# A change to a kernel

A Trainium2 kernel in raw Bass. Each change is traced through the code before it is run; then its result is given, and at the end why.

## The inputs

From the reference program:

~~~python
kernel_name = 'mk_conv_preact_d2_conv_nchw256_r4_79ef8e'
~~~

The reference program's inputs, by name, type and shape:

~~~text
x: float32 [8, 64, 16, 16]
L0_conv_Wq: float32 [64, 64]
L0_conv_Wk: float32 [64, 64]
L0_conv_Wv: float32 [64, 64]
L0_conv_off_w: float32 [144, 64, 3, 3]
L0_conv_off_b: float32 [144]
L0_conv_attn_w: float32 [72, 64, 3, 3]
L0_conv_attn_b: float32 [72]
L0_conv_Wo: float32 [64, 64]
L1_conv_p1_w: float32 [32, 64, 3, 3]
L1_conv_p1_b: float32 [32]
L1_conv_p2_w: float32 [32, 64, 3, 3]
L1_conv_p2_b: float32 [32]
L1_conv_p_w: float32 [64, 32, 3, 3]
L1_conv_p_gn_g: float32 [64]
L1_conv_p_gn_b: float32 [64]
L1_conv_c1_w: float32 [64, 64, 1, 1]
L1_conv_gn1_g: float32 [64]
L1_conv_gn1_b: float32 [64]
L1_conv_c2_w: float32 [64, 64, 3, 3]
L1_conv_c2_b: float32 [64]
~~~

## The kernel

This version passes the check below. Parts that the changes do not touch are left out, as marked.

~~~python
from contextlib import ExitStack
import numpy as np
import concourse.bass as bass
from concourse import mybir
ALU = mybir.AluOpType
ACT = mybir.ActivationFunctionType
F32 = mybir.dt.float32
F32R = mybir.dt.float32r
I32 = mybir.dt.int32
AX_X = mybir.AxisListType.X
N, C, H, W = 8, 64, 16, 16
HEADS, KS = 8, 3
K2 = KS * KS
HD = C // HEADS
CD = 32
P = 128
HALF = N // 2
DUO = 2
HW = H * W
PW = W + 2
NCH = 3 * K2 * HEADS
KHW = K2 * HEADS * W
EPS = 1e-5
LO_ROW = 32
STEP = 0.5 * (W - 1) * (2.0 / W)
CHUNKS = ((0, 2), (2, 4), (6, 4), (10, 4), (14, 2))
NC = len(CHUNKS)
XM = 4
# ... lines 29 to 35 stand in the diff
VW = W + 2 * PADX
FULL = 2 * (W - 1) + 1
DYS = (0, -1, 1, -2, 2)
STEPS_X = ((-2, 4), (-2, 4), (-2, 4), (-1, 2), (-1, 2))
BASES = (-2, -2, -2, -1, -1)
STEP0 = (0, 4, 8, 12, 14)
BASE0 = 16
CELLS = 21
GROUPS = ((0, 8, 2), (8, 16, 5))
APPLY = ((0,), (1,), (2,), (3, 4))
# ... lines 46 to 59 stand in the diff
C_RAMP = C_GD + P
C_ID = C_RAMP + 2 * W - 1
NCONST = C_ID + P
def shape_constants():
    c = np.zeros((P, NCONST), np.float32)
    i = np.arange(P)
    c[i, C_ID + i] = 1
    same_group = (i[:, None] % C) // 2 == (i[None, :] % C) // 2
    c[:, C_GB:C_GB + P] = 0.5 * (same_group & (i[:, None] // C == i[None, :] // C))
    c[:, C_GD:C_GD + P] = c[:, C_GB:C_GB + P] * np.where(i[:, None] == i[None, :], 1, -1)
    c[:, C_RAMP:C_RAMP + 2 * W - 1] = np.arange(1 - W, W)
    return c
def build(nc, x, consts, w_off, w_v, off_bias, w_o, w12, b12, wp, wc1, wc2, vecs, out):
    with ExitStack() as ctx:
        def sb(name, shape, dt=F32):
            return ctx.enter_context(nc.sbuf_tensor(name, shape, dt))
        def sem(name):
            return ctx.enter_context(nc.semaphore(name))
        cst = sb("cst", [P, NCONST])
        x_b = sb("x_b", [P, HALF, HW])
        w12_s = sb("w12_s", [P, K2, C])
        wc1_s = sb("wc1_s", [P, C])
        wc2_s = sb("wc2_s", [P, K2, C])
        wp_s = sb("wp_s", [P, K2, 2, C])
        w_v_s = sb("w_v_s", [P, C])
        bias_s = sb("bias_s", [P, NCH])
        bias_r = sb("bias_r", [P, NCH], F32R)
        ones_r = sb("ones_r", [P, P], F32R)
        u = sb("u", [P, 3 * K2, W, HEADS])
        mod = sb("mod", [P, K2, W, HEADS])
        dist = sb("dist", [P, 2 * CKM])
# ... lines 91 to 93 left out
        cell = sb("cell", [P, ND, CXM])
        vd = sb("vd", [P, ND, 2, VCOLS, C])
        part = sb("part", [P, PARTS, ND, CVM])
        comb_t = sb("comb_t", [P, W // 2, P])
        w_o_s = sb("w_o_s", [P, C])
        edge = sb("edge", [P, CKM])
        vmin = sb("vmin", [P, NC])
        vfar_sum = sb("vfar_sum", [P, NC])
        vflag = sb("vflag", [P, 2, NC])
        vtotal = sb("vtotal", [1, 1])
        vcount = sb("vcount", [1, 1], I32)
        ones = sb("ones", [P, 1])
        warm = sb("warm", [P, 1])
        pow_out = sb("pow_out", [P, 1])
        v, dv = vd[:, :, 0], vd[:, :, 1]
        lo_rows = slice(0, C)
        vfar = part[:, :, :, :].rearrange("p b d s -> p (b d s)")[:, 0:VW * C].rearrange("p (x c) -> p x c", c=C)
        fmove = sb("fmove", [P, 1])
        fcell = sb("fcell", [P, W * HEADS])
        hat_flat = hat[:, :, :, :].rearrange("p b d s -> p (b d s)")
        fdist = hat_flat[:, 0:2 * KHW].rearrange("p (a k q) -> p a k q", a=2, k=K2)
        fprod = hat_flat[:, 2 * KHW:3 * KHW].rearrange("p (k q) -> p k q", k=K2)
        fpart = hat_flat[:, 3 * KHW:3 * KHW + W * C].rearrange("p (x c) -> p x c", c=C)
        far_sum = prod[:, 0:W * C].rearrange("p (x c) -> p x c", c=C)
        far_t = prod[:, W * C:2 * W * C].rearrange("p (j q) -> p j q", q=P)
        vec_s = sb("vec_s", [P, 5])
        b12_s = sb("b12_s", [P, 1])
        bn = sb("bn", [P, NORMS, HALF, 6])
        mv = sb("mv", [P, NORMS, HALF, 2])
        sq = sb("sq", [P, NORMS, N])
        ab = sb("ab", [P, NORMS, 4, N])
# ... lines 125 to 141 stand in the diff
            "p (b r q) -> p b r q", b=2, r=2) for i in range(2))
        pooled = sb("pooled", [P, 2, PW, PW])
        c_aff = x_b
        pre = comb_t[:, :, :].rearrange("p j q -> p (j q)").rearrange("p (n q) -> p n q", q=HW)
        g2 = sb("g2", [P, HALF, PW, PW])
        u_flat = u[:, :, :, :].rearrange("p k x h -> p (k x h)")
        res, x1_b = (u_flat[:, i * HALF * HW:(i + 1) * HALF * HW].rearrange("p (n q) -> p n q", q=HW)
                     for i in range(2))
        psum = ctx.enter_context(nc.psum_tensor("bank", [P, 8, 512], F32))
        bank = [psum[:, i, :] for i in range(8)]
        comb_bank, cell_bank, y0_banks = bank[4], bank[5], bank[6:8]
        ld_x = [sem(f"ld_x{i}") for i in range(2)]
        ld_gb = sem("ld_gb")
        ld_cst = sem("ld_cst")
        pow_warm = sem("pow_warm")
        ld_w0 = [sem(f"ld_w0_{i}") for i in range(4)]
        ld_w12, ld_wp, ld_vec, ld_c = sem("ld_w12"), sem("ld_wp"), sem("ld_vec"), sem("ld_c")
        zeroed = sem("zeroed")
        bias_zero = sem("bias_zero")
        v_zero = sem("v_zero")
        w_high = sem("w_high")
        w_pair_ready = sem("w_pair_ready")
        w_split = sem("w_split")
        bias_high = sem("bias_high")
        bias_low = sem("bias_low")
        g_normed = sem("g_normed")
        g_shifted = sem("g_shifted")
        w_v_ready = sem("w_v_ready")
        g_high = sem("g_high")
        g_low = sem("g_low")
        g_copied = sem("g_copied")
# ... lines 173 to 184 left out
        moved = [[sem(f"moved{i}_{k}") for i in range(ND)] for k in range(2)]
# ... lines 186 to 232 left out
        v_dram = nc.dram_tensor("v_rows", [P + 2 * (H - 1) * N, W * C], F32, kind="Internal").ap()
# ... lines 234 to 236 left out
        lo, hi = slice(0, C), slice(C, P)
        def inner(tile, n0, n, part=slice(0, P)):
            return tile[part, n0:n0 + n, 1:H + 1, 1:W + 1]
        def rows_cols(ap):
            return ap.rearrange("p (y x) -> p y x", x=W)
        def group_stats(s):
            b, q = {G0: (7, 0), G_IN: (5, 0), G_IN + 1: (4, 0), G_C1: (2, HW), G_C1 + 1: (6, HW), G_P: (0, HW),
                    G_P + 1: (4, HW)}[s]
            return bank[b][:, q:q + 3 * HALF]
        def cell_blocks(c, g):
            q0, q1, _ = GROUPS[g]
            cols = (q1 - q0) * CHUNKS[c][1] * HEADS
            n = -(-cols // P)
            return n, cols // n, 2 * g, bank[(2, 3)[g]]
        def group_ps(c, g):
            q0, q1, _ = GROUPS[g]
            n = (q1 - q0) * CHUNKS[c][1] * HEADS
            return bank[3][:, 2 * P:2 * P + n] if g else cell_bank[:, 0:n]
        def cells_ps(c, i):
            cx = CHUNKS[c][1] * HEADS
# ... lines 257 to 259 left out
        def base_sums(c, engine, queue):
            cx = CHUNKS[c][1] * HEADS
            taps = prod[:, 0:K2 * CELLS * cx].rearrange("p (k s) -> p k s", k=K2)[:, :, BASE0 * cx:CELLS * cx]
# ... lines 263 to 275 left out
        def _(sp):
            for k in range(2):
                ns = slice(2 * k, 2 * k + 2)
                sp.dma_start(x_b[lo, ns, :], x_d[ns].rearrange("n c p -> c n p")).then_inc(ld_x[k], 16)
            sp.dma_start(cst[:, 0:C_RAMP], consts[:, 0:C_RAMP]).then_inc(ld_gb, 16)
            sp.dma_start(w_raw, w_off).then_inc(ld_w0[1], 16)
# ... lines 282 to 284 left out
            for rows in (lo, hi):
# ... lines 286 to 290 left out
            def row_parts(i):
                d = DYS[i] * N
                return (slice(0, P - d), slice(d, P)) if d > 0 else (slice(-d, P), slice(0, P + d))
            sp.wait_ge(v_zero, 2)
            sp.wait_ge(dv_zero, 1)
            for k, copied in enumerate((1, 4)):
                sp.wait_ge(v_ready, copied)
                sp.wait_ge(dv_ready, k + 1)
                for i in range(1, ND):
                    dst, src = row_parts(i)
                    at = BASES[i] - BASES[0]
                    xa, xb = max(PIECES[k], at), PIECES[k + 1]
                    sp.dma_start(vd[dst, i, :, xa - at:xb - at, :], vd[src, 0, :, xa:xb, :]).then_inc(moved[k][i], 16)
            for rows in (lo, hi):
                for b in range(2):
                    sp.dma_start(w12_s[rows, :, b * CD:(b + 1) * CD], w12[b]).then_inc(ld_w12, 16)
                sp.dma_start(wc1_s[rows, :], wc1).then_inc(ld_c, 16)
                sp.dma_start(wc2_s[rows, :, :], wc2).then_inc(ld_c, 16)
            sp.wait_ge(wp_zero, 1)
            for half in range(2):
                for k in range(2):
                    rows = slice(half * C + k * CD, half * C + (k + 1) * CD)
                    sp.dma_start(wp_s[rows, :, k, :], wp).then_inc(ld_wp, 16)
            sp.wait_ge(flag_sb, 1)
            count = sp.value_load(vcount[0:1, 0:1], min_val=0, max_val=2 * NC * P)
            with sp.If(count > 0):
                sp.wait_ge(far_row_done, 1)
                pad = (H - 1) * N
                flat = vfar[:, 0:W, :].rearrange("p x c -> p (x c)")
                sp.dma_start(v_dram[0:pad, :], flat[0:pad, :]).then_inc(far_v0, 16)
                sp.dma_start(v_dram[pad + P:, :], flat[0:pad, :]).then_inc(far_v0, 16)
                sp.dma_start(v_dram[pad:pad + P, :],
                             v[:, 0, 2:2 + W, :].rearrange("p x c -> p (x c)")).then_inc(far_v0, 16)
                sp.wait_ge(far_v0, 48)
                with sp.Fori(0, FULL) as k:
                    sp.wait_ge(far_row_done, k + 1)
                    sp.dma_start(vfar[:, PADX:PADX + W, :].rearrange("p x c -> p (x c)"),
                                 v_dram[bass.ds(k * N, P), :]).then_inc(far_v, 16)
            for n in range(0, HALF, 2):
                sp.wait_ge(res_ready, n + 1)
                for half, rows in enumerate((lo, hi)):
                    sp.dma_start(out_d[n, half], res[rows, n, :]).then_inc(stored, 16)
            sp.wait_ge(stored, 2 * 16 * HALF)
        @block.gpsimd
        def _(pool):
# ... lines 336 to 345 stand in the diff
            nc.gpsimd.tensor_tensor(pow_out[:, :], ones[:, :], half_pow[:, 0:1], ALU.pow).then_inc(pow_warm, 1)
            def rstd(s, cols):
                pool.wait_ge(var_ready, s + 1)
                nc.gpsimd.tensor_tensor(ab[:, s, 2, 0:cols], ab[:, s, 1, 0:cols], half_pow[:, 0:cols],
                                        ALU.pow).then_inc(rstd_ready, 1)
            rstd(G0, HALF)
            def borders_and_mask():
                pool.wait_ge(off_ps, NC)
                nc.gpsimd.memset(keep[:, :], 1.0).then_inc(keep_ready, 1)
                pool.wait_ge(keep_ready, 1)
                nc.gpsimd.memset(keep[:, :].rearrange("p (r i) -> p r i", i=W)[:, :, W - 1:W], 0.0)
                for padded in (g1, pooled, g2):
                    last = nc.gpsimd.memset(padded[:, :, :, :], 0.0)
                last.then_inc(borders, 1)
            pool.wait_ge(g_low, len(RANGES))
            nc.gpsimd.memset(wp_s[:, :, :, :], 0.0).then_inc(wp_zero, 1)
            pool.wait_ge(v_zero, 2)
            for k, copied in enumerate((1, 4)):
                xa, xb = PIECES[k], min(PIECES[k + 1], VCOLS - 1)
                pool.wait_ge(v_ready, copied)
                nc.gpsimd.tensor_tensor(dv[:, 0, xa:xb, :], v[:, 0, xa + 1:xb + 1, :], v[:, 0, xa:xb, :],
                                        ALU.subtract).then_inc(dv_ready, 1)
            for c in range(NC):
                pool.wait_ge(prod_ready, ND * (c + 1))
                if c:
                    pool.wait_ge(part_ready, ND * c)
                base_sums(c, nc.gpsimd, pool)
                if c == NC - 2:
                    borders_and_mask()
            for s in range(G_IN, NORMS):
                rstd(s, DUO)
        def image_parts(n, r):
            rows, m = (lo, hi)[n // HALF], n % HALF
            xa, xb = max(RANGES[r][0], 1), min(RANGES[r][1], W + 1)
            return (g_t[:, xa:xb, 1:H + 1, n].rearrange("p x y -> p y x"),
                    rows_cols(x_b[rows, m, :])[:, :, xa - 1:xb - 1],
                    ab[rows, G0, 2, m:m + 1], ab[rows, G0, 3, m:m + 1])
        @block.scalar
        def _(act):
            for k in range(2):
                ns = slice(2 * k, 2 * k + 2)
                act.dma_start(x_b[hi, ns, :], x_d[HALF:N][ns].rearrange("n c p -> c n p")).then_inc(ld_x[k], 16)
            act.wait_ge(zeroed, 1)
            nc.scalar.activation(warm[:, :], ones[:, :], ACT.Sigmoid)
            nc.scalar.activation(dv[:, 1:ND].rearrange("p d x c -> p d (x c)"),
                                 ones[:, :].unsqueeze(1).to_broadcast([P, ND - 1, VCOLS * C]), ACT.Copy,
                                 scale=0.0).then_inc(dv_zero, 1)
            act.wait_ge(ld_w0[2], 32)
# ... lines 394 to 404 stand in the diff
                for n in range(DVE_IMAGES[r], N):
                    to, image, scale, shift = image_parts(n, r)
                    nc.scalar.activation(to, image, ACT.Identity, bias=shift, scale=scale).then_inc(g_ready, 1)
            def copy_high(r):
                act.wait_ge(g_normed, r + 1)
                from_act = sum(N - n for n in DVE_IMAGES[0:r + 1])
# ... lines 411 to 418 stand in the diff
            copy_high(1)
            def copy_values(half):
                act.wait_ge(v_zero, 2)
                act.wait_ge(v_ps, half + 1)
                for b in range(2 * half, 2 * half + 2):
                    nc.scalar.activation(v[:, 0, 2 + 4 * b:2 + 4 * (b + 1), :],
                                         bank[4 + b][:, :].rearrange("p (x q) -> p x q", q=P)[:, :, 0:C],
                                         ACT.Copy).then_inc(v_ready, 1)
# ... lines 427 to 438 stand in the diff
                                                ACT.Copy)
                last.then_inc(u_ready, 1)
            def sizes(c):
                w = CHUNKS[c][1]
                return w, K2 * w * HEADS
            def functions(c, part, i):
                w, ck = sizes(c)
                return hat[:, c % 2, i, part * ck:(part + 1) * ck].rearrange("p (k x h) -> p k x h", x=w, h=HEADS)
            def displacement(c, part):
                x0, w = CHUNKS[c]
                return u[:, part * K2:(part + 1) * K2, x0:x0 + w, :]
            def sizes_and_modulation(c):
                x0, w = CHUNKS[c]
                xs = slice(x0, x0 + w)
                act.wait_ge(u_ready, c + 1)
                nc.scalar.activation(mod[:, :, xs, :], u[:, 2 * K2:, xs, :], ACT.Sigmoid).then_inc(mod_ready, 1)
                nc.scalar.activation(dist[:, 0:2 * K2 * w * HEADS].rearrange("p (k x h) -> p k x h", x=w, h=HEADS),
                                     u[:, 0:2 * K2, xs, :], ACT.Abs, scale=STEP).then_inc(dist_done, 1)
                if c >= 2:
                    act.wait_ge(prod_ready, ND * (c - 1))
            def row_distances(c):
                for i in range(1, ND):
                    nc.scalar.activation(functions(c, 1, i), displacement(c, 1), ACT.Abs, bias=-float(DYS[i]),
                                         scale=STEP).then_inc(dist_done, 1)
            def short_of(c):
                for i in range(1, ND):
                    nc.scalar.activation(functions(c, 0, i), displacement(c, 0), ACT.Relu, bias=float(i - 2),
                                         scale=-STEP).then_inc(dist_done, 1)
            def row_hats(c):
                _, ck = sizes(c)
# ... lines 469 to 472 left out
            def steps_x(c):
                _, ck = sizes(c)
# ... lines 475 to 479 left out
            def copy_sums(c, g):
# ... lines 481 to 484 left out
                nc.scalar.activation(cell_t[0:size, b0:b0 + n, :],
                                     bank_ps[0:size, 0:n * P].rearrange("p (b q) -> p b q", q=P),
                                     ACT.Copy).then_inc(cell_ts, 1)
            def evacuate(c):
                x0, w = CHUNKS[c]
                act.wait_ge(part_used, ND * (c + 1))
                nc.scalar.activation(comb_t[:, x0 // 2:(x0 + w) // 2, :],
                                     comb_bank[:, 0:w * C].rearrange("p (j q) -> p j q", q=P),
                                     ACT.Copy).then_inc(comb_ts, 1)
# ... lines 494 to 504 left out
            for c in range(NC):
                if c:
                    evacuate(c - 1)
                    if c + 1 < NC:
                        sizes_and_modulation(c + 1)
                copy_sums(c, 0)
                if c + 1 < NC:
                    row_distances(c + 1)
                copy_sums(c, 1)
                if c + 1 < NC:
# ... lines 515 to 517 left out
                if c + 2 < NC:
                    copy_offsets(c + 2)
            evacuate(NC - 1)
            def branches(g):
# ... lines 522 to 525 left out
                nc.scalar.activation(r12[:, 1], both[hi], ACT.Relu, bias=b12_s[hi, 0:1]).then_inc(r12_ready, 1)
                if g:
                    act.wait_ge(scanned, 2)
                nc.scalar.activation(r12[:, 0].rearrange("p r (x y) -> p r y x", y=H),
                                     both[lo].rearrange("p r (y x) -> p r y x", x=W), ACT.Relu,
                                     bias=b12_s[lo, 0:1]).then_inc(r12_ready, 1)
# ... lines 532 to 552 left out
            for n in range(1, HALF, 2):
                act.wait_ge(res_ready, n + 1)
                for half, rows in enumerate((lo, hi)):
                    act.dma_start(out_d[n, half], res[rows, n, :]).then_inc(stored, 16)
        @block.vector
        def _(ve):
# ... lines 559 to 565 left out
            def norm_stats(s, views, loads=()):
                cols = len(views)
                for n, view in enumerate(views):
# ... lines 569 to 594 left out
            def far_displacements():
                def wait(n):
                    ve.wait_ge(far, n)
                def run(base, steps):
                    for j, ins in enumerate(steps):
# ... lines 600 to 603 left out
                ux = u[:, 0:K2, :, :].rearrange("p k x h -> p k (x h)")
                uy = u[:, K2:2 * K2, :, :].rearrange("p k x h -> p k (x h)")
                m = mod[:, :, :, :].rearrange("p k x h -> p k (x h)")
                def hat_steps(a, src, i):
                    t = fdist[:, a]
                    ramp = cst[:, bass.ds(C_RAMP + i, 1)]
                    return [lambda: nc.vector.tensor_copy(fmove[:, :], ramp),
                            lambda: nc.vector.tensor_scalar(t, src, STEP, fmove[:, 0:1], ALU.mult, ALU.subtract),
# ... lines 612 to 616 left out
                def cell_steps(i):
                    return hat_steps(0, ux, i) + [
# ... lines 619 to 621 left out
                        lambda: nc.vector.tensor_tensor(
                            fpart.rearrange("p x (h e) -> p (x h) e", e=HD),
                            vfar[:, bass.ds(i, W), :].rearrange("p x (h e) -> p (x h) e", e=HD),
                            fcell[:, :].unsqueeze(2).to_broadcast([P, W * HEADS, HD]), ALU.mult),
# ... lines 626 to 628 left out
                ve.wait_ge(part_used, ND * NC)
# ... lines 630 to 640 left out
                for b in range(2):
                    last = nc.vector.tensor_copy(far_t[:, b * W // 4:(b + 1) * W // 4, :],
                                                 bank[b][:, :].rearrange("p (j q) -> p j q", q=P))
                last.then_inc(far_ts, 1)
                ve.wait_ge(far_y, 1)
                for par in range(2):
                    add_input(par, 0, CHUNKS[-1][0] // 2).then_inc(far_added, 1)
                ve.wait_ge(far_added, 2)
            def add_input(par, j0, j1):
                def columns(t):
                    return t[:, :, :].rearrange("p n (y j a) -> p a j y n", a=2, j=W // 2)[:, par, j0:j1]
                return nc.vector.tensor_tensor(columns(x1), y0_banks[par][:, :].rearrange(
                    "p (j y n) -> p j y n", y=H, n=HALF)[:, j0:j1], columns(x_b), ALU.add)
            def residual(c):
                x0, w = CHUNKS[c]
                ve.wait_ge(y0_ps, c + 1)
                for par in range(2):
                    last = add_input(par, x0 // 2, (x0 + w) // 2)
                return last
            nc.vector.memset(g_t[:, :, :, :], 0.0).then_inc(g_zero, 1)
            norm_stats(G0, [x_b[:, n, :] for n in range(HALF)], ld_x)
            group_variance(G0, HALF)
            row = slice(LO_ROW, LO_ROW + 1)
            ve.wait_ge(bias_high, 1)
            nc.vector.tensor_tensor(bias_r[row, :], bias_s[row, :], bias_r[row, :].bitcast(F32),
                                    ALU.subtract).then_inc(bias_low, 1)
            ve.wait_ge(ld_w0[0], 32)
            ve.wait_ge(zeroed, 2)
            nc.vector.tensor_copy(w_v_pair[lo, :], w_v_s[lo, :])
            link(nc.vector.tensor_copy(w_v_cross[:, :], w_v_s[:, :]))
            nc.vector.tensor_tensor(w_v_cross[hi, :], w_v_s[hi, :], w_v_cross[hi, :].bitcast(F32),
                                    ALU.subtract).then_inc(w_v_ready, 1)
            affine(G0, HALF)
            ve.wait_ge(norm_ready, 1)
            ve.wait_ge(g_zero, 1)
            from_act = 0
            for r, (xa, xb) in enumerate(RANGES):
                for n in range(DVE_IMAGES[r]):
                    to, image, scale, shift = image_parts(n, r)
                    last = nc.vector.tensor_scalar(to, image, scale, shift, ALU.mult, ALU.add)
                last.then_inc(g_normed, 1)
                from_act += N - DVE_IMAGES[r]
                ve.wait_ge(g_normed, r + 1)
                if from_act:
                    ve.wait_ge(g_ready, from_act)
                nc.vector.tensor_copy(g_pair[lo, xa:xb], g_t[:, xa:xb]).then_inc(g_high, 1)
                ve.wait_ge(g_high, r + 1)
                nc.vector.tensor_tensor(g_cross[lo, xa:xb], g_t[:, xa:xb], g_pair[lo, xa:xb].bitcast(F32),
                                        ALU.subtract).then_inc(g_low, 1)
# ... lines 690 to 697 stand in the diff
                cx = w * HEADS
                ck = K2 * cx
                cv = w * C
                cells = prod[:, 0:K2 * CELLS * cx].rearrange("p (k q s) -> p q k s", k=K2, s=cx)
                bases = slice(BASE0, BASE0 + ND)
                def product(i):
                    at, n = STEPS_X[i]
                    base = cells[:, BASE0 + i:BASE0 + i + 1]
                    return nc.vector.tensor_tensor(
                        cells[:, STEP0[i]:STEP0[i] + n],
                        hat[:, c % 2, at + 3:at + 3 + n, 0:ck].rearrange("p d (k s) -> p d k s", s=cx),
                        base.to_broadcast([P, n, K2, cx]), ALU.mult)
                def weighted(to, kind, i, xa, n, stride, weights):
                    v0 = vd[:, i, kind, xa:xa + w, :]
                    moved_by = bass.AP(v0.tensor, v0.offset, [v0.ap[0], [stride, n], [HD, cx], [1, HD]])
                    return nc.vector.tensor_tensor(to.rearrange("p d (q e) -> p d q e", e=HD), moved_by,
                                                   weights.unsqueeze(3).to_broadcast([P, n, cx, HD]), ALU.mult)
                def next_part():
                    n = applied[0]
                    applied[0] += 1
                    if n >= PARTS:
                        ve.wait_ge(part_used, n - PARTS + 1)
                    return part[:, n % PARTS, :, 0:cv]
                def apply_bases():
                    to = next_part()
                    ve.wait_ge(base_steps, 4 * (c + 1))
                    last = weighted(to, 0, 0, x0, ND, 2 * VCOLS * C, cell[:, :, 0:cx])
                    last.then_inc(part_ready, 1)
                def apply_steps(rows):
                    to = next_part()
                    d = 0
                    for i in rows:
# ... lines 730 to 736 left out
                        last = weighted(to[:, d:d + n], 1, i, x0 + at + 2 - BASES[i] + BASES[0], n, C,
# ... lines 738 to 744 left out
                made_bases = tick(nc.vector.tensor_tensor(
                    cells[:, bases], hat[:, c % 2, :, ck:2 * ck].rearrange("p d (k s) -> p d k s", s=cx),
                    mod[:, :, x0:x0 + w, :].rearrange("p k x h -> p k (x h)").unsqueeze(1).to_broadcast(
                        [P, ND, K2, cx]), ALU.mult))
# ... lines 749 to 755 left out
                if c == NC - 1:
                    ve.wait_ge(prod_ready, ND * NC)
                    window_test()
                for m, rows in enumerate(APPLY):
# ... lines 760 to 762 left out
                if c == NC - 1:
                    ve.wait_ge(flag_ps, 1)
                    link(nc.vector.tensor_reduce(vtotal[:, :], bank[1][0:1, 0:2 * NC], AX_X, ALU.add))
                    nc.vector.tensor_copy(vcount[:, :], vtotal[:, :]).then_inc(flag_sb, 1)
                apply_bases()
            def window_test():
                ve.wait_ge(far_test, NC)
                nc.vector.tensor_scalar(vflag[:, 0, :], vmin[:, :], 0.0, None, ALU.is_le)
                nc.vector.tensor_scalar(vflag[:, 1, :], vfar_sum[:, :], 0.0, None, ALU.is_gt).then_inc(flag_in, 1)
            for c in range(NC):
                chunk(c)
            ve.wait_ge(flag_sb, 1)
            count = ve.value_load(vcount[0:1, 0:1], min_val=0, max_val=2 * NC * P)
            with ve.If(count > 0):
                far_displacements()
            residual(NC - 1).then_inc(x1_ready, 1)
            def x1_stats(g):
                norm_stats(G_IN + g, [x1[:, DUO * g + j, :] for j in range(DUO)])
            def first_input(g):
                s = G_IN + g
                ve.wait_ge(rstd_ready, s + 1)
                for j in range(DUO):
                    n = DUO * g + j
                    nc.vector.tensor_scalar(inner(g1, n, 1)[:, 0], rows_cols(x1[:, n, :]), ab[:, s, 0, j:j + 1],
                                            ab[:, s, 2, j:j + 1], ALU.subtract, ALU.mult).then_inc(g1_ready, 1)
# ... lines 788 to 800 left out
            def reverse(ap):
                n = ap.ap[-1][1]
                return bass.AP(ap.tensor, ap.offset + n - 1, [ap.ap[0], [-1, n]])
            def pools(g):
                for k, b in enumerate((1, 0)):
# ... lines 806 to 811 left out
                for r, rows in enumerate((lo, hi)):
                    nc.vector.tensor_tensor(pooled[rows, g, 1:H + 1, 1:W + 1],
                                            maxima[:, 0, r].rearrange("p (x y) -> p y x", y=H),
# ... lines 815 to 854 left out
            ve.wait_ge(x1_b_ready, 1)
            results(0)
            results(1)
        @block.tensor
        def _(pe):
            ident = cst[:, C_ID:C_ID + P]
            def group_mean(s, cols=DUO):
                pe.wait_ge(stats_in, s + 1)
                stat = group_stats(s)
                nc.tensor.matmul(stat[:, 0:2 * cols], cst[:, C_GB:C_GB + P],
                                 mv[:, s, 0:cols, :].rearrange("p n t -> p (n t)"), start=True, stop=True)
                nc.tensor.matmul(stat[:, 2 * cols:3 * cols], cst[:, C_GD:C_GD + P], mv[:, s, 0:cols, 0], start=True,
                                 stop=True).then_inc(stats_ps, 1)
            def keep_warm(n, ps):
                for _ in range(n):
                    nc.tensor.matmul(ps.rearrange("p (a q) -> p a q", q=P), ones_r[:, :],
                                     ones_r[:, :].unsqueeze(1).to_broadcast([P, 4, P]), start=True, stop=True)
            pe.wait_ge(zeroed, 2)
            keep_warm(WARM_LOAD, bank[0][:, :])
            pe.wait_ge(ld_gb, 16)
            group_mean(G0, HALF)
            keep_warm(WARM_START, bank[0][:, :])
            def values(half):
                pe.wait_ge(w_v_ready, 1)
                for ready in (g_low, g_copied, g_shifted):
                    pe.wait_ge(ready, len(RANGES) - 1 + half)
                for x in range(half * W // 2, (half + 1) * W // 2):
                    for src, w in ((g_pair, w_v_pair), (g_cross, w_v_cross)):
                        last = nc.tensor.matmul(bank[4 + x // 4][:, (x % 4) * P:(x % 4 + 1) * P].rearrange(
                            "p (a c) -> p a c", c=C), src[:, x + 1, 1:H + 1, :].rearrange("p y n -> p (y n)"),
# ... lines 885 to 924 stand in the diff
                cx = CHUNKS[c][1] * HEADS
                pe.wait_ge(prod_ready, ND * c + rows)
                for b in range(n):
                    for t in range(K2):
                        at = (t * CELLS + q0) * cx + b * size
                        last = nc.tensor.matmul(out_ps[0:size, b * P:(b + 1) * P], prod[:, at:at + size], ident,
                                                start=(b == 0 and t == 0), stop=(b == n - 1 and t == K2 - 1),
                                                is_transpose=True)
                last.then_inc(tap_ps, 1)
            def cells_back(c, g):
                n, size, b0, _ = cell_blocks(c, g)
                pe.wait_ge(cell_ts, len(GROUPS) * c + g + 1)
                out_ps = group_ps(c, g)
                for b in range(n):
                    last = nc.tensor.transpose(out_ps[:, b * size:(b + 1) * size], cell_t[0:size, b0 + b, :],
                                               cst[0:size, C_ID:C_ID + size])
                last.then_inc(cell_ps, 1)
            def row_sum(c, m):
                w, nd = CHUNKS[c][1], TERMS[m]
                n = ND * c + m
                pe.wait_ge(part_ready, n + 1)
                for d in range(nd):
                    for j in range(w // 2):
                        last = nc.tensor.matmul(comb_bank[:, j * P:(j + 1) * P], part[:, n % PARTS, d, j * P:(j + 1) * P], ident,
                                                start=(m == 0 and d == 0 and j == 0),
                                                stop=(m == ND - 1 and d == nd - 1 and j == w // 2 - 1),
                                                is_transpose=True)
                last.then_inc(part_used, 1)
            def project(out_banks, src, j0, j1, done):
                for par in range(2):
                    rows = slice(par * C, (par + 1) * C)
                    for half in range(2):
                        last = nc.tensor.matmul(
                            out_banks[par][half * C:(half + 1) * C, j0 * C:j1 * C], w_o_s[rows, :],
                            src[rows, j0:j1, :].rearrange("p j (y n) -> p j y n", n=N)[
                                :, :, :, half * HALF:(half + 1) * HALF], start=True, stop=True)
                last.then_inc(done, 1)
            def y0(c):
                x0, w = CHUNKS[c]
                pe.wait_ge(comb_ts, c + 1)
# ... lines 965 to 984 stand in the diff
                tap_sum(c, 0)
                if c:
                    y0(c - 1)
                cells_back(c, 0)
                tap_sum(c, 1)
                cells_back(c, 1)
                if c == NC - 1:
                    pe.wait_ge(flag_in, 1)
                    nc.tensor.matmul(bank[1][0:1, 0:2 * NC], ones[:, :],
# ... lines 994 to 1001 stand in the diff
                    row_sum(c, m)
            y0(NC - 1)
            with pe.If(count > 0):
                pe.wait_ge(far_ts, 1)
                for j in range(W // 2):
                    last = nc.tensor.transpose(bank[j // 4][:, (j % 4) * P:(j % 4 + 1) * P],
                                               far_sum[:, 2 * j:2 * j + 2, :].rearrange("p x c -> p (x c)"), ident)
                last.then_inc(far_tp, 1)
                pe.wait_ge(far_ts, 2)
                project(y0_banks, far_t, 0, W // 2, far_y)
            keep_warm(WARM_IN[0], bank[0][:, :])
            group_mean(G_IN)
            keep_warm(WARM_IN[1], bank[0][:, :])
            group_mean(G_IN + 1)
            keep_warm(WARM_IN[2], bank[0][:, :])
            def image(ap):
                return ap.rearrange("p (y x) -> p y x", x=W)
            def window(tile, rows, n, t):
                ky, kx = t // KS, t % KS
                return tile[rows, n, ky:ky + H, kx:kx + W]
            def branch_conv(g, between):
                for t in range(K2):
                    if t in between:
                        group_mean(between[t])
                    for r, rows in enumerate((lo, hi)):
                        for b in range(2):
                            for k in range(2):
                                cols = slice(b * C + k * CD, b * C + (k + 1) * CD)
                                last = nc.tensor.matmul(image(bank[R12_BANK[g] + r][cols, 0:HW]),
                                                        w12_s[rows, t, b * CD:(b + 1) * CD],
                                                        window(g1, rows, DUO * g + k, t),
                                                        start=(t == 0), stop=(t == K2 - 1))
                last.then_inc(r12_ps, 1)
            def skip_conv(g):
                for r, rows in enumerate((lo, hi)):
                    for k in range(2):
                        last = nc.tensor.matmul(image(bank[C1_BANK[g] + r][k * C:(k + 1) * C, 0:HW]), wc1_s[rows, :],
                                                window(g1, rows, DUO * g + k, K2 // 2), start=True, stop=True)
                last.then_inc(c_ps, 1)
            def pool_conv(g, between):
                pe.wait_ge(pooled_ready, 2 * (g + 1))
                for t in range(K2):
                    if t in between:
                        group_mean(between[t])
                    for r, rows in enumerate((lo, hi)):
                        for k in range(2):
                            last = nc.tensor.matmul(image(bank[P_BANK[g] + r][k * C:(k + 1) * C, 0:HW]),
                                                    wp_s[rows, t, k, :], window(pooled, rows, g, t),
                                                    start=(t == 0), stop=(t == K2 - 1))
                last.then_inc(p_ps, 1)
            def out_conv(g, between):
                pe.wait_ge(g2_ready, g + 1)
                pe.wait_ge(g2_half, g + 1)
                for t in range(K2):
                    if t in between:
                        group_mean(between[t])
                    for k, rows in enumerate((lo, hi)):
                        for r in range(2):
                            last = nc.tensor.matmul(image(bank[OUT_BANK[g] + k][r * C:(r + 1) * C, 0:HW]),
                                                    wc2_s[rows, t, :], window(g2, rows, DUO * g + r, t),
                                                    start=(t == 0), stop=(t == K2 - 1))
# ... lines 1063 to 1075 left out
def kernel(**inputs):
# ... lines 1077 to 1083 left out
    def by_tap(off, attn):
        off = off.reshape((HEADS, K2, 2) + off.shape[1:])
        attn = attn.reshape((1, HEADS, K2) + attn.shape[1:])
        both = _np.concatenate([_np.moveaxis(off, 2, 0), attn])
        return _np.swapaxes(both, 1, 2).reshape((NCH,) + attn.shape[3:])
    w = by_tap(l0["off_w"], l0["attn_w"]).transpose(1, 2, 3, 0)
    w_off = w.reshape(C, K2, NCH)
    taps = lambda t: t.transpose(1, 2, 3, 0).reshape(t.shape[1], K2, t.shape[0])
    twice = lambda t: _np.concatenate([t, t])
    arrays = {
        "x": a["x"], "consts": shape_constants(), "w_off": w_off, "w_v": l0["Wv"].T,
        "off_bias": by_tap(l0["off_b"], l0["attn_b"]).reshape(1, NCH),
# ... lines 1096 to 1107 left out
    args.append(nc.dram_tensor("out_0", (N, C, H, W), F32, kind="ExternalOutput").ap())
    build(nc, *args)
    return _run(nc, [feed], core_ids=[0]).results[0]["out_0"]
~~~

## The check

Each version is built for the chip and then run in the instruction-level simulator with its race detector on. The run must end, and the outputs must be finite and agree with the reference within bounds. A version can fail by a data race, a semaphore race, a deadlock, NaN or inf, wrong values, a read of memory that it has not written, or a refusal by the build. The simulator fills memory that was never written with NaN and refuses most reads of bytes that still belong to an earlier tile.

## Change 1, to the kernel above

~~~diff
--- before.py
+++ after.py
@@ -29,7 +29,7 @@
 CKM = K2 * XM * HEADS
 CXM = XM * HEADS
 CVM = XM * C
-CONV_BANKS = ((1,), (0, 1), (0, 1), (0, 1), (0,))
+CONV_BANKS = ((2,), (0, 1), (0, 1), (0, 1), (0,))
 WIN = 2
 ND = 2 * WIN + 1
 PADX = W - 1
@@ -46,14 +46,14 @@
 TERMS = (4, 4, 4, 4, 5)
 VCOLS = W + 3
 PIECES = (0, 5, VCOLS)
-RANGES = ((0, 5), (5, 10), (10, PW))
+RANGES = ((0, 4), (4, 9), (9, PW))
 DVE_IMAGES = (N, N // 2, N)
-LOW_TAPS = (0, 5, K2)
-BEFORE = (0, 1, 2, 0, 0)
-BETWEEN = (3, 2, 2, 0, 0)
+LOW_TAPS = (0, 2, KS)
+BEFORE = (0, 0, 1, 0, 0)
+BETWEEN = ((0, 2), (0,), (0,), (), ())
 WARM_LOAD, WARM_START, WARM_CHUNK = 11, 26, (0, 0, 0, 16, 10)
 WARM_IN = (5, 4, 0)
-PARTS = 3
+PARTS = 5
 G0, G_IN, G_C1, G_P, NORMS = 0, 1, 3, 5, 7
 C_GB = 0
 C_GD = C_GB + P
@@ -125,17 +125,20 @@
         half_pow = sb("half_pow", [P, N])
         x1 = sb("x1", [P, HALF, HW])
         neg_b = sb("neg_b", [P, 1])
+        g_t = part[0:C, :, :, :].rearrange("p b d s -> p (b d s)")[:, 0:PW * PW * N].rearrange(
+            "p (x y n) -> p x y n", x=PW, y=PW)
         w_raw = prod[0:C, 0:K2 * NCH].rearrange("p (t q) -> p t q", q=NCH)
+        w_first = w_raw[:, KS - 1, :]
+        w_turned = bass.AP(w_first.tensor, w_first.offset, [w_first.ap[0], [KS * NCH, KS], [-NCH, KS], [1, NCH]])
         with ExitStack() as conv_scope:
             def conv_sb(name, shape, dt=F32R):
                 return conv_scope.enter_context(nc.sbuf_tensor(name, shape, dt))
-            g_t = conv_sb("g_t", [C, PW, PW, N], F32)
             g_pair = conv_sb("g_pair", [P, PW, PW, N])
             g_cross = conv_sb("g_cross", [P, PW, PW, N])
-            w_pair = conv_sb("w_pair", [P, 2 * KS, NCH])
+            w_pair = conv_sb("w_pair", [P, 2, KS, NCH])
             w_v_pair = conv_sb("w_v_pair", [P, C])
             w_v_cross = conv_sb("w_v_cross", [P, C])
-            w_cross = conv_sb("w_cross", [P, K2, NCH])
+            w_cross = conv_sb("w_cross", [P, KS, KS, NCH])
         g1 = sb("g1", [P, HALF, PW, PW])
         keep = sb("keep", [C, DUO * HW])
         r12, maxima = (v[lo_rows, i].rearrange("p x c -> p (x c)")[:, 0:HALF * HW].rearrange(
@@ -336,10 +339,10 @@
             nc.gpsimd.memset(ones[:, :], 1.0).then_inc(zeroed, 1)
             nc.gpsimd.memset(bias_s[:, :], 0.0).then_inc(bias_zero, 1)
             nc.gpsimd.memset(half_pow[:, :], -0.5)
-            nc.gpsimd.memset(g_pair[:, PW - 1, :, :].bitcast(F32), 0.0)
+            nc.gpsimd.memset(g_pair[:, :, PW - 1, :].bitcast(F32), 0.0)
             nc.gpsimd.memset(ones_r[:, :].bitcast(F32), 1.0)
             nc.gpsimd.memset(w_v_pair[:, :].bitcast(F32), 0.0)
-            nc.gpsimd.memset(w_pair[:, 1::2, :].bitcast(F32), 0.0).then_inc(zeroed, 1)
+            nc.gpsimd.memset(w_pair[:, 1, :, :].bitcast(F32), 0.0).then_inc(zeroed, 1)
             nc.gpsimd.memset(dv[:, 0, VCOLS - 1, :], 0.0).then_inc(v_zero, 1)
             nc.gpsimd.memset(v, 0.0).then_inc(v_zero, 1)
             pool.wait_ge(zeroed, 2)
@@ -394,11 +397,9 @@
             nc.scalar.activation(bias_r[:, :], bias_s[:, :], ACT.Copy).then_inc(bias_high, 1)
             act.wait_ge(ld_w0[1], 16)
             act.wait_ge(zeroed, 2)
-            nc.scalar.activation(w_pair[hi, 0::2, :], w_raw[:, 1::KS, :], ACT.Copy).then_inc(w_pair_ready, 1)
-            nc.scalar.activation(w_pair[lo, :, :].rearrange("p (y s) q -> p y s q", s=2),
-                                 w_raw.rearrange("p (y x) q -> p y x q", x=KS)[:, :, 0::2, :],
-                                 ACT.Copy).then_inc(w_pair_ready, 1)
-            nc.scalar.activation(w_cross[lo, :, :], w_raw, ACT.Copy).then_inc(w_high, 1)
+            nc.scalar.activation(w_pair[hi, 0], w_turned[:, 1], ACT.Copy).then_inc(w_pair_ready, 1)
+            nc.scalar.activation(w_pair[lo], w_turned[:, 0::2], ACT.Copy).then_inc(w_pair_ready, 1)
+            nc.scalar.activation(w_cross[lo], w_turned, ACT.Copy).then_inc(w_high, 1)
             def normalised(r):
                 act.wait_ge(g_zero, 1)
                 act.wait_ge(norm_ready, 1)
@@ -411,8 +412,7 @@
                 if from_act:
                     act.wait_ge(g_ready, from_act)
                 xa, xb = RANGES[r]
-                xl = max(xa, 1)
-                nc.scalar.activation(g_pair[hi, xl - 1:xb - 1], g_t[:, xl:xb], ACT.Copy).then_inc(g_shifted, 1)
+                nc.scalar.activation(g_pair[hi, xa:xb, 0:PW - 1], g_t[:, xa:xb, 1:PW], ACT.Copy).then_inc(g_shifted, 1)
                 nc.scalar.activation(g_cross[hi, xa:xb], g_t[:, xa:xb], ACT.Copy).then_inc(g_copied, 1)
             copy_high(0)
             normalised(1)
@@ -427,12 +427,7 @@
             def copy_offsets(c):
                 x0 = CHUNKS[c][0]
                 act.wait_ge(off_ps, c + 1)
-                if c == 0:
-                    for j in range(2):
-                        last = nc.scalar.activation(u[:, :, x0 + j, :],
-                                                    bank[1 + j][:, j * NCH:(j + 1) * NCH].rearrange(
-                                                        "p (k h) -> p k h", h=HEADS), ACT.Copy)
-                for b, k in enumerate(CONV_BANKS[c] if c else ()):
+                for b, k in enumerate(CONV_BANKS[c]):
                     xa = x0 + 2 * b
                     last = nc.scalar.activation(u[:, :, xa:xa + 2, :].rearrange("p k x h -> p x k h"),
                                                 bank[k][:, 0:2 * NCH].rearrange("p (x k h) -> p x k h", x=2, h=HEADS),
@@ -690,8 +685,8 @@
                 if r == 0:
                     ve.wait_ge(w_high, 1)
                     for t0, t1 in zip(LOW_TAPS, LOW_TAPS[1:]):
-                        nc.vector.tensor_tensor(w_cross[hi, t0:t1, :], w_raw[:, t0:t1, :],
-                                                w_cross[lo, t0:t1, :].bitcast(F32), ALU.subtract).then_inc(w_split, 1)
+                        nc.vector.tensor_tensor(w_cross[hi, t0:t1], w_turned[:, t0:t1],
+                                                w_cross[lo, t0:t1].bitcast(F32), ALU.subtract).then_inc(w_split, 1)
             applied = [0]
             def chunk(c):
                 x0, w = CHUNKS[c]
@@ -885,40 +880,44 @@
                             w[:, :].unsqueeze(1).to_broadcast([P, 2, C]), start=(src is g_pair),
                             stop=(src is g_cross))
                 last.then_inc(v_ps, 1)
-            def column_ps(c, j):
-                if c == 0:
-                    return bank[1 + j][:, j * NCH:(j + 1) * NCH]
-                return bank[CONV_BANKS[c][j // 2]][:, (j % 2) * NCH:(j % 2 + 1) * NCH]
             def ranges_for(x):
-                return 1 + sum(xb <= min(x + KS, PW - 1) for _, xb in RANGES)
-            def pair_taps(c, j):
-                x = CHUNKS[c][0] + j
+                return 1 + sum(xb <= min(x, PW - 1) for _, xb in RANGES)
+            def fed_by(c, b):
+                x, ps = CHUNKS[c][0] + 2 * b, bank[CONV_BANKS[c][b]]
+                columns = ((1, ps[:, 0:2 * NCH], slice(1, KS)), (2, ps[:, 0:2 * NCH], slice(0, 2)),
+                           (0, ps[:, 0:NCH], slice(KS - 1, KS)), (3, ps[:, NCH:2 * NCH], slice(0, 1)))
+                return [(x + xi, to, kx) for xi, to, kx in columns if 0 < x + xi < PW - 1]
+            def column_rows(tile, x, ky):
+                return tile[:, x, ky:ky + H, :].rearrange("p y n -> p (y n)")
+            def pair_taps(c, b):
                 for ready in (g_high, g_shifted):
-                    pe.wait_ge(ready, ranges_for(x))
-                if c and j == (2 if c == 1 else 0):
+                    pe.wait_ge(ready, ranges_for(CHUNKS[c][0] + 2 * b + KS))
+                if c and b == 0:
                     pe.wait_ge(u_ready, c)
-                for t in range(2 * KS):
-                    ky, single = t // 2, t % 2
-                    nc.tensor.matmul(column_ps(c, j), g_pair[:, x + 2 * single, ky:ky + H, :].rearrange("p y n -> p (y n)"),
-                                     w_pair[:, t, :], start=(t == 0), stop=False)
-            def cross_taps(c, j):
-                x = CHUNKS[c][0] + j
+                for i, (x, to, kx) in enumerate(fed_by(c, b)):
+                    for t in range(2):
+                        nc.tensor.matmul(to, column_rows(g_pair, x, 2 * t),
+                                         w_pair[:, t, kx].rearrange("p k q -> p (k q)"), start=(i == 0 and t == 0),
+                                         stop=False)
+            def cross_taps(c, b):
                 for ready in (g_low, g_copied):
-                    pe.wait_ge(ready, ranges_for(x))
-                for t in range(K2):
-                    ky, kx = t // KS, t % KS
-                    if c == 0 and t in LOW_TAPS:
-                        pe.wait_ge(w_split, LOW_TAPS.index(t) + 1)
-                    nc.tensor.matmul(column_ps(c, j), g_cross[:, x + kx, ky:ky + H, :].rearrange("p y n -> p (y n)"),
-                                     w_cross[:, t, :], start=False, stop=False)
+                    pe.wait_ge(ready, ranges_for(CHUNKS[c][0] + 2 * b + KS))
+                for ky in range(KS):
+                    if c == 0 and ky in LOW_TAPS:
+                        pe.wait_ge(w_split, LOW_TAPS.index(ky) + 1)
+                    for x, to, kx in fed_by(c, b):
+                        nc.tensor.matmul(to, column_rows(g_cross, x, ky),
+                                         w_cross[:, ky, kx].rearrange("p k q -> p (k q)"), start=False, stop=False)
                 if c == 0:
                     pe.wait_ge(bias_low, 1)
-                last = nc.tensor.matmul(column_ps(c, j), ones_r[:, :], bias_r[:, :], start=False, stop=True)
-                if j == CHUNKS[c][1] - 1:
+                last = nc.tensor.matmul(bank[CONV_BANKS[c][b]][:, 0:2 * NCH].rearrange("p (x q) -> p x q", x=2),
+                                        ones_r[:, :], bias_r[:, :].unsqueeze(1).to_broadcast([P, 2, NCH]),
+                                        start=False, stop=True)
+                if b == len(CONV_BANKS[c]) - 1:
                     last.then_inc(off_ps, 1)
-            def conv_column(c, j):
-                pair_taps(c, j)
-                cross_taps(c, j)
+            def conv_pair(c, b):
+                pair_taps(c, b)
+                cross_taps(c, b)
             def tap_sum(c, g):
                 q0, _, rows = GROUPS[g]
                 n, size, _, out_ps = cell_blocks(c, g)
@@ -965,20 +964,16 @@
                 project(y0_banks, comb_t, x0 // 2, (x0 + w) // 2, y0_ps)
             pe.wait_ge(w_pair_ready, 2)
             pe.wait_ge(ld_cst, 16)
-            for j in range(CHUNKS[0][1]):
-                pair_taps(0, j)
-            for j in range(CHUNKS[0][1]):
-                cross_taps(0, j)
+            conv_pair(0, 0)
             for half in range(2):
-                for j in range(2 * half, 2 * half + 2):
-                    conv_column(1, j)
+                conv_pair(1, half)
                 values(half)
             pe.wait_ge(v_ready, 4)
             pe.wait_ge(ld_w0[3], 16)
-            pending = [(c, j) for c in range(2, NC) for j in range(CHUNKS[c][1])]
+            pending = [(c, b) for c in range(2, NC) for b in range(len(CONV_BANKS[c]))]
             for c in range(NC):
                 for k in range(BEFORE[c]):
-                    conv_column(*pending.pop(0))
+                    conv_pair(*pending.pop(0))
                 if WARM_CHUNK[c]:
                     pe.wait_ge(u_ready, NC)
                     keep_warm(WARM_CHUNK[c], bank[0][:, :])
@@ -994,8 +989,8 @@
                                      vflag[:, :, :].rearrange("p a c -> p (a c)"), start=True,
                                      stop=True).then_inc(flag_ps, 1)
                 for m in range(ND):
-                    if m < BETWEEN[c]:
-                        conv_column(*pending.pop(0))
+                    if m in BETWEEN[c]:
+                        conv_pair(*pending.pop(0))
                     if c == NC - 1 and m == ND - 1:
                         pe.wait_ge(flag_sb, 1)
                         count = pe.value_load(vcount[0:1, 0:1], min_val=0, max_val=2 * NC * P)
~~~

### Trace

**Step 1. The diff, hunk by hunk.**
- Constants: chunk 0 convolves into bank 2 instead of bank 1 (old code: banks 1 and 2). `RANGES`, `LOW_TAPS`, `BEFORE`, `BETWEEN` change; `PARTS` goes from 3 to 5.
- Buffers: `g_t` becomes a view of `part`; `w_turned` is a reversed view of `w_raw`; `w_pair` is [P,2,3,216], `w_cross` is [P,3,3,216].
- Pool: zeroes y row 17 of `g_pair`, and `w_pair[:, 1]`.
- ACT: weight copies read `w_turned`; `g_pair[hi]` is shifted in y instead of x; `copy_offsets` loses its chunk 0 case.
- DVE: `w_split` runs per ky.
- PE: two output columns per matmul, `conv_pair`, new waits and schedule.

**Step 2. Space.** `part` grows from 3·5·256·4 = 15360 to 25600 bytes, +10240. The conv scope loses `g_t`, 18·18·8·4 = 10368 bytes. `w_pair` stays at 6·216·4 bytes, and `w_cross` at 9·216·4. The conv-scope peak falls by 128 bytes. The visible successors (`g1`, `keep`, `pooled`, `g2`: 5184+2048+2592+5184 = 15008) stay below the remaining conv scope of about 34208. The view needs 2592 floats of 6400. Space closes.

**Step 3. Is `w_turned` the right matrix?** Its offset is tap 2, with steps 3·216 for ky, −216 for the turned index i, and 1. So entry (ky,i) is tap 3·ky+2−i, that is kx = 2−i; the lowest is tap 0 and the highest tap 8, in bounds. The copies have at most three free dimensions: `w_turned[:, 0::2]` is [1296,2], [−216,3], [1,216]. The DVE operands have the same rank as `weighted`'s. All the inputs are fp32 in SBUF, and both DVE inputs start at partition 0.

**Step 4. Column algebra.** For output pair X, X+1, input column X+xi feeds X with kx=xi and X+1 with kx=xi−1. For xi=1, i=1 then 2: `slice(1, KS)`. For xi=2, i=0 then 1: `slice(0, 2)`. For xi=0, only X with i=2, first half. For xi=3, only X+1 with i=0, second half. These match. Columns 0 and 17 are skipped and are zero padding. The first entry xi=1 is never skipped (X+1 runs 1 to 15), so its `start` matmul covers all 432 columns, inside one bank's 512. Half-width matmuls then add to set bits, as the Trainium skill's PSUM page describes for matmuls without `first_mm`. The bias matmul covers both columns and stops the group.

**Step 5. Row algebra.** t=0 reads rows 0..15: lo carries ky 0, hi holds g at y+1 and carries ky 1. t=1 reads rows 2..17: lo is ky 2, hi meets `w_pair[hi, 1]`, zeroed. Could NaN times zero arise at hi row 17? ACT writes only `0:PW - 1`; row 17 is written by `memset(g_pair[:, :, PW - 1, :]...)`, and Pool's later memset increments `zeroed` to 2, which PE awaits. DVE's lo copy overwrites lo row 17 and also follows `ve.wait_ge(zeroed, 2)`; ACT's `w_pair` copies follow `act.wait_ge(zeroed, 2)`. In `values`, hi of `g_pair` is finite and `w_v_pair[hi]` stays zero.

**Step 6. Range waits.** `ranges_for(X+3)`: X=0 gives 1 (columns 0..3 ready). X=2 gives col 5, 2 ranges (to 8). X=4 gives col 7, 2. X=6 gives col 9, 3. X=14 caps at 17, 3. Every maximum column is covered. `values(0)` reads columns 1..8 with 2 ranges ending at 9, exactly enough; `values(1)` waits for 3. `LOW_TAPS` yields splits (0,2) and (2,3); ky=0 waits for 1, ky=2 for 2.

**Step 7. Can DVE's `part` writes hit `g_t` while ACT still reads it?** `copy_high(2)` reads floats 1296..2591, overlapping slots 1 and 2. ACT's copies increment `g_shifted` and `g_copied`. `values(1)` waits for 3 of each, then `v_ps`, then ACT's `v_ready`, and PE does `pe.wait_ge(v_ready, 4)` before any `tap_sum` or `cells_back`. DVE's first apply weights come from `cells_ps`, the product of `cells_back`; its wait is in left-out lines. That dependence puts all `g_t` reads before slot 0 is written. `apply_bases` is later on DVE. DVE's own reads of `g_t` are covered by `g_low`, which `values(1)` also awaits at 3, so the same chain orders them. No race is printed here.

**Step 8. Slot count.** `next_part` n=4 needs no wait, n=5 waits `part_used` 1, n=24 waits 20. PE uses the same `n % PARTS`. `vfar` needs 46·64 = 2944 floats, fits, and follows `part_used` 25.

**Step 9. Banks.** Chunk 0 is read from bank 2 by `copy_offsets(0)`, matching `CONV_BANKS`. `tap_sum(0,0)` reuses bank 2 after `prod_ready`, which depends on u from that copy. Banks 0 and 1 for chunk c are rewritten only after `u_ready` ≥ c at b=0; b=1 follows in PE order, and `u_ready` counts the copy of both banks. `keep_warm` in bank 0 at c=3 waits for `u_ready` 5.

**Step 10. Schedule.** `pending` has (2,0),(2,1),(3,0),(3,1),(4,0). c=0 takes two at m=0 and 2, c=1 one, c=2 one before and one at m=0: five. ACT's `copy_offsets(3)` ends its iteration 1 and needs (3,1), which PE issues at the start of c=2. From ACT, PE's chunk 1 needs `evacuate(0)`, chunk 1 copies and, for `conv_pair(3, 0)`, `copy_offsets(2)`, all earlier on ACT. `conv_pair(4,0)` needs `u_ready` 4, from that same copy. No cycle. Pool's `off_ps` 5 wait is met in chunk 2, before its c=3 use.

**Step 11. The earlier `u_ready` wait.** Formerly chunk 1 waited for `u_ready` 1 at j=2, after `values(0)`; now `conv_pair(1, 0)` waits before `values(0)`. If ACT ran `copy_values(0)` ahead of `copy_offsets(0)`, this would be a cycle. The ACT calls are in left-out lines 494–504. What is printed: `copy_offsets(0)` needs only `off_ps` 1, from `conv_pair(0, 0)`, which needs one range and the weights, already produced. No printed line closes a cycle.

**Step 12. Freed conv memory.** `g1`, `pooled` and `g2` are zeroed, and `keep` is filled, after `off_ps` 5, which follows the last conv matmul, while `values` ran earlier on PE. ACT's and DVE's writes there precede those matmuls through their semaphores.

**Step 13. Weighing.** Algebra, ranges, banks and slots all hold. The riskiest new access is DVE writing `part` over `g_t`, closed by `pe.wait_ge(v_ready, 4)` ahead of `cells_back`. The remaining doubt is the unseen ACT call order against the earlier `u_ready` wait, which would give a hang. The forecast is a pass.

Verdict before the run: it passes the check (chance of passing: 82 in 100).

### Result

The version passed the check. It also gave the right result on a Trainium2 chip.

## Why change 1 passed

A near version failed with a data race:

~~~text
RaceCondition: Serialization hazard (Pool instruction with Q7 core 4 writing SBUF partitions 64-79 then Pool instruction with Q7 core 0 writing SBUF partitions 64-79): the earlier instruction is Pool instruction #7 and engine Pool is only synchronized with Pool instructions through #4 when the current instruction issues; two Q7 cores both reading, or both writing, the same 16 SBUF partitions at the same time can corrupt data and hang the Pool engine (seen on trn2 hardware). Make the Pool engine wait for the earlier instruction's completion before it issues the current one.
Earlier instruction:
[cut]
~~~

From that version to this one:

~~~diff
--- before.py
+++ after.py
@@ -340,8 +340,8 @@
             nc.gpsimd.memset(bias_s[:, :], 0.0).then_inc(bias_zero, 1)
             nc.gpsimd.memset(half_pow[:, :], -0.5)
-            nc.gpsimd.memset(g_pair[hi, :, PW - 1, :].bitcast(F32), 0.0)
+            nc.gpsimd.memset(g_pair[:, :, PW - 1, :].bitcast(F32), 0.0)
             nc.gpsimd.memset(ones_r[:, :].bitcast(F32), 1.0)
             nc.gpsimd.memset(w_v_pair[:, :].bitcast(F32), 0.0)
-            nc.gpsimd.memset(w_pair[hi, 1, :, :].bitcast(F32), 0.0).then_inc(zeroed, 1)
+            nc.gpsimd.memset(w_pair[:, 1, :, :].bitcast(F32), 0.0).then_inc(zeroed, 1)
             nc.gpsimd.memset(dv[:, 0, VCOLS - 1, :], 0.0).then_inc(v_zero, 1)
             nc.gpsimd.memset(v, 0.0).then_inc(v_zero, 1)
~~~

The easiest break was among Pool's back-to-back memsets. Change 1 moves one zeroed region to `g_pair[:, :, PW - 1, :]` and another to `w_pair[:, 1, :, :]`. Only the `hi` half of each needs Pool's zeros, because DVE and ACT later overwrite `lo`.

The near version cleared just `hi`. An operand starting at partition 64 puts Q7 core 0 on partitions 64-79. A full-height memset puts core 4 there. Nothing in the printed sequence waits between them, and the message has core 4 then core 0 writing 64-79. The likely pairs are `half_pow` then `g_pair[hi, ...]`, or `w_v_pair` then `w_pair[hi, 1, ...]`; the cut message does not name the buffers.

With `[:, ...]` each core keeps its own 16 partitions in every neighbouring memset, so the cores need no wait between them. The GPSIMD page says consecutive Pool instructions are no barrier between cores; the two-core write rule comes from the message, and so does the count from the start partition, since it has core 0 writing partitions 64-79.

The wider clears then meet DVE's `lo` copy and ACT's `w_pair[lo]` copy. `ve.wait_ge(zeroed, 2)` and `act.wait_ge(zeroed, 2)` put both after the memsets. The result is also right on a chip.

The trace in hindsight. Step 5 decided the part of the real risk it saw: Pool's wider clears are ordered before the `lo` writes by `zeroed` at 2. It did not ask which Q7 core writes which partitions, nor whether Pool's neighbouring memsets share a start partition, so the hazard of the near version was never closed.

Recounted and agreeing: 34208 conv bytes left, a peak 128 lower, slots of 1280 floats, five pending pairs, `n=24` waiting for 20. Step 7 rested on the left-out wait before the weighted products, and step 11 on the left-out ACT call order. The pass settles that neither bit in this run; the hang in step 11 did not occur.

To carry over. When a change alters the start partition of a Pool operand, map the Q7 cores from that start and compare with the unwaited Pool instructions beside it: two cores both reading, or both writing, the same 16 partitions need a completion wait, an explicit drain or equal starts.
